# A change to a kernel

A Trainium2 kernel in Tile. Each change is traced through the code before it is run; then its result is given, and at the end why.

## The reference

~~~python
import numpy as np
import jax
import jax.numpy as jnp
def _softmax(x, axis=-1):
    return jax.nn.softmax(x, axis=axis)
def _gelu(x):
    return jax.nn.gelu(x, approximate=True)
def _silu(x):
    return jax.nn.silu(x)
def _sigmoid(x):
    return jax.nn.sigmoid(x)
def _layernorm(x, axis=-1, eps=1e-05):
    m = jnp.mean(x, axis=axis, keepdims=True)
    v = jnp.var(x, axis=axis, keepdims=True)
    return (x - m) / jnp.sqrt(v + eps)
def _scatter_add(tgt, idx, src, axis=0):
    return tgt.at[idx].add(src)
def _segment_sum(src, seg, n):
    return jax.ops.segment_sum(src, seg, n)
kernel_name = 'mk_adaln_d1_jaxref_r4_0a29e5'
def setup_inputs(seed: int=0):
    np.random.seed(seed)
    _w = jnp.asarray
    def _L0_attn_setup():
        import jax, jax.numpy as jnp
        import numpy as np
        B, C, L = (64, 128, 1024)
        key = jax.random.key(seed)
        x = jax.random.normal(key, (B, C, L), dtype=jnp.float32)
        return {'x': x}
    _L0_attn_in = _L0_attn_setup()
    def _L0_ffn_setup():
        import jax, jax.numpy as jnp
        import numpy as np
        D_MODEL = 1024
        D_FF = 2752
        key = jax.random.key(seed)
        k1, k2, k3, k4 = jax.random.split(key, 4)
        x = jax.random.normal(k1, (2, 512, D_MODEL), dtype=jnp.float32)
        W_gate = jax.random.normal(k2, (D_FF, D_MODEL), dtype=jnp.float32) * D_MODEL ** (-0.5)
        W_up = jax.random.normal(k3, (D_FF, D_MODEL), dtype=jnp.float32) * D_MODEL ** (-0.5)
        W_down = jax.random.normal(k4, (D_MODEL, D_FF), dtype=jnp.float32) * D_FF ** (-0.5)
        return {'x': x, 'W_gate': W_gate, 'W_up': W_up, 'W_down': W_down}
    _L0_ffn_in = _L0_ffn_setup()
    _L0_c = _w((lambda *s: np.random.randn(*s).astype(np.float32) * 0.05)(2, 1024))
    _L0_wmod = _w((lambda *s: np.random.randn(*s).astype(np.float32) * 0.05)(1024, 6 * 1024) * 1024 ** (-0.5))
    _d = {'L0_attn_x': _L0_attn_in['x'], 'L0_ffn_W_gate': _L0_ffn_in['W_gate'], 'L0_ffn_W_up': _L0_ffn_in['W_up'], 'L0_ffn_W_down': _L0_ffn_in['W_down'], 'L0_c': _L0_c, 'L0_wmod': _L0_wmod}
    _x0 = _d['L0_attn_x']
    _d['L0_attn_x'] = jax.random.normal(jax.random.fold_in(jax.random.key(seed), 1), (2, 2048, 1024), dtype=_x0.dtype)
    del _x0
    return _d
def reference(L0_attn_x, L0_ffn_W_gate, L0_ffn_W_up, L0_ffn_W_down, L0_c, L0_wmod):
    def _L0_attn_ref(x):
        import jax, jax.numpy as jnp
        import numpy as np
        B, C, L = (64, 128, 1024)
        b, c, l = x.shape
        q = jnp.transpose(x, (2, 0, 1))
        scale = jnp.asarray(c, x.dtype) ** 0.5
        scores = jnp.einsum('lnc,lmc->lnm', q, q) / scale
        prob = jax.nn.softmax(scores, axis=-1)
        msg = jnp.einsum('lnm,lmc->lnc', prob, q)
        return x + jnp.transpose(msg, (1, 2, 0))
    def _L0_ffn_ref(x, W_gate, W_up, W_down):
        import jax, jax.numpy as jnp
        import numpy as np
        D_MODEL = 1024
        D_FF = 2752
        out_shape = x.shape[:-1] + (W_down.shape[0],)
        xf = x.reshape(-1, x.shape[-1])
        up = jnp.einsum('td,fd->tf', xf, W_up)
        gate = jax.nn.silu(jnp.einsum('td,fd->tf', xf, W_gate))
        h = gate * up
        y = jnp.einsum('tf,df->td', h, W_down)
        return y.reshape(out_shape)
    x = L0_attn_x
    mod = (_silu(L0_c) @ L0_wmod).reshape(L0_c.shape[0], 6, 1, -1)
    sa, ca, ga, sb, cb, gb = (mod[:, 0], mod[:, 1], mod[:, 2], mod[:, 3], mod[:, 4], mod[:, 5])
    ga = (2 * (ga >= 0) - 1) * jnp.maximum(jnp.abs(ga), 0.25)
    gb = (2 * (gb >= 0) - 1) * jnp.maximum(jnp.abs(gb), 0.25)
    h = _layernorm(x, axis=-1) * (1 + ca) + sa
    x = x + ga * _L0_attn_ref(h)
    h = _layernorm(x, axis=-1) * (1 + cb) + sb
    x = x + gb * _L0_ffn_ref(h, L0_ffn_W_gate, L0_ffn_W_up, L0_ffn_W_down)
    return x
_drawn_inputs = setup_inputs
def setup_inputs(seed=0):
    import zlib
    import numpy as np
    out = dict(_drawn_inputs(seed))
    spreads = {}
    factors = {}
    for name, (base, spread) in spreads.items():
        noise = np.random.default_rng([zlib.crc32(name.encode()), seed]).standard_normal(out[name].shape)
        drawn = base * np.exp(spread * noise) if base else spread * noise
        out[name] = jnp.asarray(drawn.astype(out[name].dtype))
    for name, factor in factors.items():
        out[name] = (out[name] * factor).astype(out[name].dtype)
    return out
~~~

## The kernel

This version passes the check below. Parts that the changes do not touch are left out, as marked.

~~~python
from contextlib import ExitStack, contextmanager
import concourse.bass as bass
import concourse.tile as tile
from concourse import bass_isa, mybir
from concourse._compat import with_exitstack
F32 = mybir.dt.float32
F16 = mybir.dt.float16
I32 = mybir.dt.int32
AF = mybir.ActivationFunctionType
ALU = mybir.AluOpType
AX = mybir.AxisListType
PSUM = bass.MemoryType.PSUM
DRAM = bass.MemoryType.DRAM
P = 128
D = 1024
KB = D // P
# ... lines 17 to 23 left out
KH = KD // 2
TU = 256
# ... lines 26 to 41 left out
    (14, 5, False, (('+', 0, 0),)),
    (8, 2, False, (('-', 3, 3), ('-', 5, 5), ('s', 3),)),
    (0, 0, False, (('+', 1, 1),)),
    (16, 4, False, ()),
    (11, 5, True, (('+', 0, 0), ('-', 5, 5),)),
    (20, 4, False, (('-', 4, 4), ('h', 4, 3, 1, 0),)),
    (1, 2, False, (('-', 2, 2),)),
    (24, 1, False, (('+', 5, 5),)),
    (4, 5, True, (('c', 3),)),
    (23, 3, False, (('c', 4),)),
    (13, 2, False, (('-', 3, 3),)),
    (18, 5, False, (('+', 2, 2), ('s', 2),)),
    (21, 1, True, (('-', 3, 3), ('+', 4, 4), ('s', 3),)),
    (5, 3, False, ()),
    (15, 2, False, (('-', 0, 0), ('+', 4, 4), ('s', 0),)),
    (19, 3, False, (('-', 1, 1), ('h', 1, 0, 1, 1),)),
    (22, 0, False, (('+', 5, 5), ('r', 4, 4), ('h', 5, 2, 0, 0), ('h', 4, 3, 0, 1),)),
)
G_LEFT = (
    ('e', 13, 1, 1), ('e', 12, 4, 1), ('e', 17, 10, 1), ('o', 't', 12, '-', 0), ('e', 15, 't', 1),
    ('o', 0, 0, '+', 1), ('o', 12, 12, '-', 0), ('o', 't', 0, '-', 10), ('e', 2, 't', 1), ('o', 't', 12, '+', 9),
    ('e', 11, 't', 1), ('o', 't', 2, '-', 0), ('e', 21, 't', -1), ('o', 16, 10, '+', 11), ('e', 10, 16, -1),
    ('o', 16, 9, '-', 16), ('o', 10, 10, '+', 12), ('o', 't', 10, '-', 8), ('e', 14, 't', -1), ('o', 8, 0, '-', 8),
    ('o', 't', 8, '-', 9), ('e', 9, 't', -1), ('o', 9, 9, '-', 13), ('e', 24, 9, -1), ('o', 9, 9, '+', 15),
    ('o', 't', 9, '-', 11), ('e', 6, 't', -1), ('o', 0, 4, '+', 0), ('e', 3, 0, 1), ('o', 't', 0, '-', 16),
    ('e', 8, 't', -1), ('o', 't', 5, '+', 0), ('e', 16, 't', -1), ('o', 15, 15, '+', 16), ('o', 16, 1, '-', 16),
    ('e', 1, 16, 1), ('o', 13, 13, '-', 15), ('o', 15, 15, '+', 12), ('o', 't', 3, '+', 13), ('e', 18, 't', 1),
    ('o', 't', 13, '-', 7), ('e', 20, 't', -1), ('o', 't', 13, '-', 2), ('e', 7, 't', 1), ('o', 3, 3, '+', 2),
    ('o', 't', 3, '-', 16), ('e', 4, 't', 1), ('o', 7, 6, '+', 7), ('e', 25, 7, 1), ('o', 2, 2, '-', 14),
    ('e', 23, 2, -1), ('o', 6, 6, '+', 2), ('o', 't', 6, '-', 4), ('e', 5, 't', -1), ('o', 14, 14, '-', 7),
    ('o', 't', 15, '+', 14), ('e', 22, 't', 1), ('o', 14, 13, '-', 14), ('e', 0, 14, -1), ('o', 't', 5, '-', 14),
    ('e', 19, 't', -1),
)
G_RIGHT = (
    ('e', 9, 0), ('e', 24, 1), ('e', 16, 2), ('e', 19, 3), ('e', 23, 4), ('e', 25, 5), ('e', 26, 6), ('e', 4, 7),
    ('o', 't', 7, '-', 4), ('e', 7, 't'), ('o', 't', 4, '-', 5), ('e', 21, 't'), ('o', 5, 5, '-', 7), ('e', 5, 5),
    ('o', 5, 1, '+', 5), ('e', 12, 5), ('o', 't', 1, '-', 0), ('e', 14, 't'), ('o', 't', 6, '-', 7), ('e', 18, 't'),
    ('o', 8, 0, '-', 2), ('e', 8, 8), ('o', 't', 8, '-', 5), ('e', 3, 't'), ('o', 5, 0, '-', 5), ('e', 2, 5),
    ('o', 't', 8, '-', 6), ('e', 10, 't'), ('o', 2, 2, '+', 6), ('o', 6, 4, '-', 6), ('e', 6, 6),
    ('o', 't', 6, '+', 5), ('e', 17, 't'), ('o', 't', 8, '-', 7), ('e', 1, 't'), ('o', 7, 3, '+', 7), ('e', 20, 7),
    ('o', 't', 4, '-', 7), ('e', 0, 't'), ('o', 't', 2, '-', 7), ('e', 22, 't'), ('o', 't', 7, '-', 0),
    ('e', 11, 't'), ('o', 't', 7, '-', 1), ('e', 15, 't'), ('o', 1, 1, '-', 8), ('o', 't', 1, '-', 3),
    ('e', 13, 't'),
)
# ... lines 86 to 92 stand in the diff
    nc = tc.nc
    V, S, G, T, Q = nc.vector, nc.scalar, nc.gpsimd, nc.tensor, nc.sync
    const = ctx.enter_context(tc.tile_pool(name="const", bufs=1))
    small = ctx.enter_context(tc.tile_pool(name="small", bufs=2))
    tmp = ctx.enter_context(tc.tile_pool(name="tmp", bufs=2))
    evp = ctx.enter_context(tc.tile_pool(name="evp", bufs=2))
    wp = ctx.enter_context(tc.tile_pool(name="wp", bufs=5))
    dr = ctx.enter_context(tc.tile_pool(name="dr", bufs=1, space=DRAM))
    ps = ctx.enter_context(tc.tile_pool(name="ps", bufs=2, space=PSUM))
    def ct(shape, name, dt=F32):
        return const.tile(shape, dt, tag=name, name=name)
    big = ct([P, 3, KB * 2 * TU], "big")
    hbt = ct([P, 8 * 4 * TU], "hbt")
    H = ct([P, NF + 1, 2, TU], "H")
    rot = ct([P, 2 * KH * TU], "rot")
    mix = ct([P, 4 * D + 3 * 2 * TU], "mix")
    wt = mix[:, 0:2 * D].bitcast(F16).rearrange("p (a b c d) -> p a b c d", a=2, b=2, c=KB)
    hp = mix[:, 2 * D:3 * D].bitcast(F16).rearrange("p (a b c) -> p a b c", a=2, b=2)
    bct = ct([P, 2, 2, TU], "bct")
    rot16 = rot.bitcast(F16).rearrange("p (s h k c) -> p s h k c", s=2, h=2, k=KH)
    zt = big[:, 2].rearrange("p (k n c) -> p k n c", k=KB, n=2)
    made = [x[1] for x in G_RIGHT if x[0] == "e"]
    hb16 = hbt.bitcast(F16).rearrange("p (o h k c) -> p o h k c", o=16, h=2, k=2)
    rb16 = rot.bitcast(F16).rearrange("p (o h k c) -> p o h k c", o=10, h=2, k=2)
    hk16 = H[:, KD].rearrange("p n c -> p (n c)").bitcast(F16).rearrange("p (h k c) -> p h k c", h=2, k=2)
    homes = [hb16[:, i] for i in range(16)] + [rb16[:, i] for i in (5, 6, 7, 8, 9, 0, 1, 2, 3, 4)] + [hk16]
    def right_of(o):
        return homes[made.index(o)]
    def plain_of(k, n):
        return right_of(G_PLAIN[2 * k + n])
    def place(i):
        return mix[:, 3 * D + i * 2 * TU:3 * D + (i + 1) * 2 * TU]
    flat = lambda t: t.rearrange("p a b -> p (a b)")
    def xtile(u):
        return big[:, u % 2].rearrange("p (k n c) -> p k n c", k=KB, n=2)
    ident = ct([P, P], "ident")
    index = tmp.tile([P, P], F32, tag="acc", name="index", bufs=1)
    V.memset(index[:, 0:1], 0.0)
    one = ct([P, 1], "one")
    V.memset(one, 1.0)
    for n in (1, 2, 4, 8, 16, 32, 64):
        V.tensor_single_scalar(index[:, n:2 * n], index[:, 0:n], float(n), ALU.add)
    at_p = ps.tile([P, 1], F32, tag="st", name="at_p")
    T.matmul(at_p, index[0:1, :], one[0:1], start=True, stop=True)
# ... lines 137 to 139 left out
    V.memset(ones, 1.0 / D)
    pick = ct([P, 34], "pick")
    V.memset(pick, 0.0)
    V.memset(pick[:, 2:3], 1.0 / D)
# ... lines 144 to 160 left out
    def top(col):
        a = small.tile([P, 1], F32, tag="p2g", name="p2g", bufs=3)
# ... lines 163 to 171 left out
    def sumsq(src, col):
        n = src.shape[-1] * (src.shape[-2] if src.ndim > 2 else 1)
        j = evp.tile([P, D], BF16, tag="junk", name="junk", bufs=1) if n <= D else mix[:, 4 * D:].bitcast(BF16)
# ... lines 175 to 179 left out
    def rsqrt(dst, v, shape, pool, tag):
# ... lines 181 to 183 left out
        for o in range(0, n, P):
            V.reciprocal(dst[:, o:min(n, o + P)], s[:, o:min(n, o + P)])
        V.scalar_tensor_tensor(s, v, EPS, dst, ALU.add, ALU.mult)
        V.scalar_tensor_tensor(s, s, -0.5, dst, ALU.mult, ALU.mult)
        V.scalar_tensor_tensor(dst, s, 1.5, dst, ALU.add, ALU.mult)
# ... lines 189 to 198 left out
    craw = small.tile([P, KB, 2], F32, tag="craw", name="craw", bufs=1)
# ... lines 200 to 210 left out
    slots_x = [hbt[:, i * 2 * D:(i + 1) * 2 * D].rearrange("p (k c) -> p k c", k=2) for i in range(4)]
    slots.insert(3, mix[:, 0:2 * D].rearrange("p (k c) -> p k c", k=2))
    last_load = [None]
    def mod_load(j, kk, slots):
        wm = slots[kk % len(slots)]
        last_load[0] = Q.dma_start(wm, wmod[2 * kk * P:(2 * kk + 2) * P, j * D:(j + 1) * D].rearrange("(k p) e -> p k e", p=P))
# ... lines 217 to 224 left out
    def mod_row(j, pm, E=S):
        row = evp.tile([P, 512], F32, tag="ev", name=f"row{j}", bufs=3)
# ... lines 227 to 245 left out
    def mod_section(j, slots, tag):
        pm = ps.tile([P, 512], F32, tag=tag, name=f"pm{j}")
        for kk in range(KB // 2):
            mod_mul(pm, kk, mod_load(j, kk, slots))
            yield
# ... lines 251 to 257 left out
    hpf = mix[:, 2 * D:3 * D]
    xnat = [t.rearrange("p (c e) -> p c e", c=2) for r in (hbt, big[:, 1], rot)
            for t in (r[:, i * 2 * D:(i + 1) * 2 * D] for i in range(r.shape[-1] // (2 * D)))]
# ... lines 261 to 303 left out
    def z_of(E, s, n, c):
        src, dst = x_tiles(s)[n][:, c], z_tiles(s)[n][:, c]
        r, nb = toks[:, s, 0, n, c:c + 1], nbs[:, s % 2, n, c:c + 1]
        if E is S:
            S.activation(dst, src, AF.Identity, scale=r, bias=nb)
        else:
            E.tensor_scalar(dst, src, r, nb, ALU.mult, ALU.add)
# ... lines 311 to 323 left out
    def x_turned(dst, k, pz, E):
        d = dst[:, k].rearrange("p n (c t) -> p n c t", c=NC)
# ... lines 326 to 332 left out
    def square(s, n, c):
        zq = wp.tile([P, 2 * KH * P], F16, tag="w", name="zq").bitcast(F32)[:, 0:D]
# ... lines 335 to 395 left out
    dgu = {(p, i): dr.tile([P, 2 * min(2, NF - 2 * p) * 4 * P], F16, tag=f"dgu{p}_{i}", name=f"dgu{p}_{i}")
# ... lines 397 to 399 left out
    dq = {(q, j): dr.tile([P, 2 * NL], F16, tag=f"dq{q}_{j}", name=f"dq{q}_{j}") for q in range(NQ) for j in range(13)}
# ... lines 401 to 403 left out
    dwd = {(m, i): dr.tile([P, 2 * KH * P], F16, tag=f"dwd{m}_{i}", name=f"dwd{m}_{i}")
# ... lines 405 to 424 left out
    class Pair:
        def __init__(self, p, slots, base=None):
# ... lines 427 to 429 left out
            self.sq = small.tile([P, 4 if base is None else 2], F32, tag="sqp", name="sqp", bufs=3)
            self.w = {}
        def load(self, blocks=(0, 2, 3, 1)):
            for i in blocks:
                mark["load"] = Q.dma_start(self.q[i], gu_src(self.p)[:, i])
        def sums(self, i):
            sumsq(self.q[i], self.sq[:, i:i + 1])
        def sums_of_two(self, i):
            sumsq(self.base[:, 2 * i * self.n:2 * (i + 1) * self.n], self.sq[:, i:i + 1])
        def scale_start(self):
            c = small.tile([P, 1], F32, tag="sqc", name="sqc")
            V.tensor_reduce(c, self.sq, AX.X, ALU.max)
            return bound(c)
        def scale_end(self, pa):
            pow2_end(pa, self.s, inv_gu[:, self.p:self.p + 1])
        def scale(self):
            self.scale_end(laid_out(self.scale_start()))
        def scale_of_top(self, a):
            pow2_of(a, self.s, inv_gu[:, self.p:self.p + 1])
        def inv(self):
            V.tensor_scalar(inv_f[:, self.p:self.p + 1], inv_gu[:, self.p:self.p + 1], mods["inv_h"], None, ALU.mult)
        def block(self, i):
            w = self.w[i] = wtile(2 * self.n, "wq")
            split(w[:, 0:self.n], w[:, self.n:], self.q[i], self.s, on_pool=i % 2 == 1 and self.p == 1)
            self.store(i, w)
        def high(self, i, on_pool):
            w = self.w[i] = wtile(2 * self.n, "wq")
            high(w[:, 0:self.n], self.q[i], self.s, on_pool)
        def low(self, i):
            w = self.w[i]
            V.scalar_tensor_tensor(w[:, self.n:], self.q[i], self.s, w[:, 0:self.n], ALU.mult, ALU.subtract)
        def store(self, i, w):
            Q.dma_start(dgu[self.p, i], w)
    class Feed:
        def __init__(self, u):
            pairs_of = lambda p: [(dgu[p, i], 2 * min(2, NF - 2 * p) * 4 * P) for i in range(4)]
            self.items = [(dq[q, j], 2 * NL) for q in GROUPS[u] for j in range(13)]
            self.items += [x for p in as_is(u) for x in pairs_of(p)] + [(dgl, 2 * D)]
            self.w = []
            self.ahead()
        def ahead(self):
            while self.items and len(self.w) < AHEAD:
                src, n = self.items.pop(0)
                w = wtile(n, "wg")
                Q.dma_start(w, src)
                self.w.append(w)
        def take(self):
# ... lines 477 to 483 stand in the diff
    AHEAD = 4
    READY = 3
    def scales_of_groups():
        V.tensor_tensor(s_q[:, 0], s_gu[:, 0:NP:2], s_gu[:, 1:NP:2], ALU.min)
# ... lines 488 to 494 stand in the diff
        regs.append(more.pop(0))
        use = lambda x: [r for r in (x[1:3] + x[4:5] if x[0] == "o" else x[2:3]) if r != "t"]
        ends = {}
        for at, x in enumerate(G_LEFT):
            for r in use(x):
                if r < 16:
                    ends[r // 2] = at
        def load(q, i):
            pair, up = G_ROWS[i // 2]
            Q.dma_start(regions[i], gu_src(2 * q + pair)[:, 2 * up + i % 2])
        at_of = {r: i for i, (r, *_) in enumerate(G_STEPS)}
        starts = {}
        for at, x in enumerate(G_LEFT):
            for r in use(x):
                starts.setdefault(r // 2, at)
        for i in sorted(range(8), key=lambda i: starts[i]):
            load(groups[0], i)
        nt = ns = 0
        for q, nxt in zip(groups, groups[1:] + (None,)):
            last = None
            for at, x in enumerate(G_LEFT):
                reg = lambda r: last if r == "t" else regs[r]
                if x[0] == "o":
                    _, to, a, sign, b = x
                    if to == "t":
                        nt += 1
                        dst = more[nt % 3]
                    else:
                        dst = regs[to]
                    V.tensor_tensor(dst, reg(a), reg(b), ALU.add if sign == "+" else ALU.subtract)
                    if to == "t":
                        last = dst
                else:
                    _, r, src, sign = x
                    ns += 1
                    w = place(ns % 5).bitcast(F16).rearrange("p (h f c) -> p h f c", h=2, f=2)
                    s = s_q[:, int(sign < 0), q:q + 1]
                    split(w[:, 0], w[:, 1], reg(src), s)
                    j = at_of[r]
                    Q.dma_start(dq[q, j // 2][:, j % 2 * NL:(j % 2 + 1) * NL], w.rearrange("p h f c -> p (h f c)"))
                for i, e in ends.items():
                    if e == at and nxt is not None:
                        load(nxt, i)
                if x[0] == "e":
                    yield
    spare = hbt[:, KB * 2 * TU:]
    def four(base, n=D):
        return [base[:, i * n:(i + 1) * n] for i in range(4)]
    Hf = H.rearrange("p a n c -> p (a n c)")
    HT = 2 * TU
    PLACE = {2: spare, 3: mix[:, 0:4 * D], 4: Hf[:, 12 * HT:20 * HT], 5: mix[:, 0:4 * D], 6: Hf[:, 12 * HT:20 * HT],
             7: mix[:, 0:4 * D], 8: Hf[:, 14 * HT:22 * HT], 9: mix[:, 0:4 * D], 10: Hf[:, 18 * HT:22 * HT]}
    class Down:
        def __init__(self):
            n = self.n = KH * P
            self.q = [rot[:, i * n:(i + 1) * n] for i in range(4)]
            self.place = [spare[:, i * n:(i + 1) * n].bitcast(F16).rearrange("p (g h c) -> p g h c", g=2, h=2)
                          for i in range(3)]
            self.at, self.w = 0, {}
        def load(self, m, blocks):
            for i in blocks:
                Q.dma_start(self.q[i], wd[m][:, i])
        def sums(self, i):
            if i == 0:
                self.sq = small.tile([P, 2], F32, tag="sqd", name="sqd")
            sumsq(rot[:, 2 * i * self.n:2 * (i + 1) * self.n], self.sq[:, i:i + 1])
        def scale_start(self):
            c = small.tile([P, 1], F32, tag="sqc", name="sqc")
            V.tensor_reduce(c, self.sq, AX.X, ALU.max)
            return bound(c)
        def scale_of_top(self, m, a):
            pow2_of(a, s_wd, inv_wd[:, m:m + 1])
        def src(self, i):
            return self.q[{3: 1, 5: 0, 6: 3, 7: 2, **PLAIN}[i]].rearrange("p (g c) -> p g c", g=2)
        def highs(self, ids):
            for i in ids:
                self.w[i] = self.place[self.at % 3]
                self.at += 1
                high(self.w[i][:, :, 0], self.src(i), s_wd, False)
        def lows(self, m, ids):
            for i in ids:
                w = self.w.pop(i)
                V.scalar_tensor_tensor(w[:, :, 1], self.src(i), s_wd, w[:, :, 0], ALU.mult, ALU.subtract)
                Q.dma_start(dwd[m, i], w.rearrange("p g h c -> p (g h c)"))
    def prep_wd_last():
        r, r1 = [spare[:, i * D:(i + 1) * D] for i in range(2)]
# ... lines 581 to 583 left out
        yield
# ... lines 585 to 587 left out
        s = small.tile([P, 1], F32, tag="s_wl", name="s_wl", bufs=1)
        scale_of(sq, s, inv_wd[:, 4:5])
        V.tensor_scalar(gbt, mods[5], inv_wd[:, 4:5], None, ALU.mult)
        yield
# ... lines 592 to 595 left out
        yield
    class LeftOver:
        r = hpf
        def load(self):
            Q.dma_start(self.r, wgl)
# ... lines 601 to 605 left out
        def high(self, a):
# ... lines 607 to 609 left out
            w = self.w = wtile(2 * D, "wl0")
            high(w[:, 0:D], self.r, s, False)
        def low(self):
            V.scalar_tensor_tensor(self.w[:, D:], self.r, self.s, self.w[:, 0:D], ALU.mult, ALU.subtract)
            Q.dma_start(dgl, self.w)
    def mod_b_shift():
        mx = small.tile([P, 1], F32, tag="mx1", name="mx1", bufs=1)
# ... lines 617 to 637 left out
    def prep(u):
        xt, z = xtile(u), zt
        def load(q):
            Q.dma_start(xt[:, q:q + 2].rearrange("p k n c -> p (k n c)"), xT[u][:, q * 2 * TU:(q + 2) * 2 * TU])
        load(0)
# ... lines 643 to 647 left out
        for q in range(0, KB, 2):
            if q + 2 < KB:
                load(q + 2)
            for k in range(q, q + 2):
                V.tensor_tensor(zf[:, k], xf[:, k], nb[1], ALU.add)
                V.tensor_tensor(zf[:, k], zf[:, k], nb[0], ALU.mult)
                yield
        new_acc = lambda: tmp.tile([P, 2 * TU], F32, tag="acc", name="acc", bufs=1)
        def total(acc, name):
            t = tmp.tile([P, 2 * TU], F32, tag="o", name=name, bufs=3)
            G.partition_all_reduce(t, acc, P, bass_isa.ReduceOp.add)
            S.activation(t, t, AF.Copy, scale=1.0 / D)
            return t
        acc = new_acc()
        for q in range(KB):
            o = tmp.tile([P, 2, TU], F32, tag="o", name="o", bufs=3)
# ... lines 664 to 666 left out
            yield
# ... lines 668 to 670 left out
            yield
        mean = total(acc, "mean")
        yield
        acc = new_acc()
        for q in range(KB):
# ... lines 676 to 678 left out
            else:
                sq = tmp.tile([P, 2 * TU], F32, tag="o", name="sq", bufs=3)
                S.activation(sq, zf[:, q], AF.Square)
                E.tensor_tensor(acc, acc, sq, ALU.add)
            yield
        pv = total(acc, "var")
        yield
        r2 = tmp.tile([P, 2 * TU], F32, tag="r2", name="r2")
        rsqrt(r2, pv, [P, 2 * TU], tmp, "r2")
        yield
        r2 = r2.rearrange("p (n c) -> p n c", n=2)
        for n in range(2):
            for q in range(KB):
# ... lines 692 to 694 left out
                if q % 2:
                    yield
    class Second:
# ... lines 698 to 703 left out
        def load(self, q):
            Q.dma_start(self.x[:, q:q + 2].rearrange("p k n c -> p (k n c)"), xT[1][:, q * 2 * TU:(q + 2) * 2 * TU])
# ... lines 706 to 710 left out
        def y_start(self, qs):
            for q in qs:
                o = self.o[q] = tmp.tile([P, 2, TU], F32, tag="o", name="o", bufs=3)
                for n in range(2):
                    S.activation(o[:, n], zt[:, q, 0], AF.Identity, scale=alpha[:, n, 0, q:q + 1], bias=beta[:, n, q:q + 1])
        def y_end(self, qs):
            for q in qs:
                o = self.o.pop(q)
# ... lines 719 to 721 left out
                if q == 0:
                    self.acc = tmp.tile([P, 2 * TU], F32, tag="acc", name="acc", bufs=1)
                else:
                    V.tensor_tensor(self.acc, self.xf[:, 0] if q == 1 else self.acc, self.xf[:, q], ALU.add)
        def total(self, name):
            t = self.t = tmp.tile([P, 2 * TU], F32, tag="r2", name=name)
            G.partition_all_reduce(t, self.acc, P, bass_isa.ReduceOp.add)
        def mean(self):
            S.activation(self.t, self.t, AF.Copy, scale=1.0 / D)
# ... lines 731 to 733 left out
        def squares(self, qs):
            for q in qs:
                if q == 0:
                    sq = self.acc = tmp.tile([P, 2 * TU], F32, tag="acc", name="acc", bufs=1)
                else:
                    sq = self.o[q] = tmp.tile([P, 2 * TU], F32, tag="o", name="sq", bufs=3)
                S.activation(sq, self.zf[:, q], AF.Square)
        def add(self, qs):
            for q in qs:
                V.tensor_tensor(self.acc, self.acc, self.o.pop(q), ALU.add)
        def root(self):
            self.s = tmp.tile([P, 2 * TU], F32, tag="o", name="rs", bufs=3)
# ... lines 746 to 756 left out
        def rest(self):
            self.total("var")
            yield
            self.mean()
            self.root()
            self.r = tmp.tile([P, 2 * TU], F32, tag="r2", name="r2")
            yield
            for i in range(7):
                self.rsqrt(i)
                if i in (1, 3, 6):
                    yield
            for n in range(2):
                for q in range(KB):
# ... lines 770 to 772 left out
                    if q % 2:
                        yield
    def first_y(between):
# ... lines 776 to 778 left out
        out_tile = lambda: tmp.tile([P, 2, TU], F32, tag="o", name="o", bufs=3)
# ... lines 780 to 799 left out
        mean = evp.tile([P, 512], F32, tag="ev", name="mean", bufs=3)[:, 0:P]
# ... lines 801 to 809 left out
    def first_dev(pm, between):
        nb = 2 * TU // P
        pv = ps.tile([P, P], F32, tag="st", name="pvar")
        for q in range(KB):
            V.tensor_tensor(zf0[:, q], xf0[:, q], pm, ALU.subtract)
            sq = (evp.tile([P, 2, TU], F32, tag="ev", name="sqe", bufs=3).rearrange("p n c -> p (n c)") if q % 2 else
                  tmp.tile([P, 2 * TU], F32, tag="o", name="sq", bufs=3))
# ... lines 817 to 839 left out
    def right_gu(u):
        regs = [zt[:, 2 * k:2 * k + 2, n] for k in range(4) for n in range(2)]
        if u > 1:
            regs.append(tmp.tile([P, 2 * TU], F32, tag="acc", name="reg", bufs=1).rearrange("p (k c) -> p k c", k=2))
        last = None
        for x in G_RIGHT:
# ... lines 846 to 848 left out
            if x[0] == "o":
                _, to, a, sign, b = x
                dst = (tmp.tile([P, 2 * TU], F32, tag="o", name="sum", bufs=3).rearrange("p (k c) -> p k c", k=2)
                       if to == "t" else regs[to])
                V.tensor_tensor(dst, reg(a), reg(b), ALU.add if sign == "+" else ALU.subtract)
                if to == "t":
                    last = dst
            else:
# ... lines 857 to 859 left out
                yield
    hb0 = hbt[:, 0:KB * 2 * TU].bitcast(F16).rearrange("p (h k c) -> p h k c", h=2, k=KB)
    late = []
    def gu_plain(p, tick, asq):
# ... lines 864 to 867 left out
        for at, i in enumerate((0, 2, 1, 3) if p == 0 else range(4)):
            m, kh = i // 2, i % 2
            w = pairs[p].w.pop(i).rearrange("p (h f k c) -> p h f k c", h=2, f=nf, k=4)
            fkj = [(f, k, j) for f in range(nf) for k in range(4) for j in range(3)]
            if p == 0 and i < 3:
                fkj.sort(key=lambda t: (0, 1 if i == 2 else 3, 2)[t[2]])
# ... lines 874 to 877 left out
            if kh and m == 0:
                for f in range(nf):
                    pt["s", f] = evp.tile([P, 2, TU], F32, tag="ev", name="silp", bufs=3)
# ... lines 881 to 885 left out
            tick(at)
    def gu_as_is(p, take, asq, tick):
# ... lines 888 to 891 left out
        for i in range(4):
# ... lines 893 to 901 left out
            if kh:
                for f in range(nf):
                    if m == 0:
                        sil = evp.tile([P, 2, TU], F32, tag="ev", name="silp", bufs=3)
# ... lines 906 to 911 left out
    def run_gen(g):
        return next(g, 0) != 0
    gbw = ct([P, KB, 2], "gbw")
    gbt = ct([P, KB, 2], "gbt")
    def gu_group(q, take, asq, tick):
# ... lines 917 to 919 left out
        e.append(evp.tile([P, 2, TU], F32, tag="ev", name="e", bufs=3))
        for at, (r, a, first, reads) in enumerate(G_STEPS):
            if at % 2 == 0:
                w2 = take().rearrange("p (t h f k c) -> p t h f k c", t=2, h=2, f=2, k=2)
            w, right = w2[:, at % 2], right_of(G_OPERAND[r])
# ... lines 925 to 929 left out
            for x in reads:
# ... lines 931 to 934 left out
                elif x[0] == "h":
                    _, u, s, pair, n = x
                    p = 2 * q + pair
                    mark["vec"] = V.scalar_tensor_tensor(H[:, 2 * p:2 * p + 2, n], e[u], inv, e[s], ALU.mult, ALU.mult)
                else:
                    sign, src, dst = x
                    in0, in1 = (acc[a], e[src]) if sign == "r" else (e[src], acc[a])
                    mark["vec"] = V.tensor_tensor(e[dst], in0, in1, ALU.add if sign == "+" else ALU.subtract)
            tick(at)
        for p in (2 * q, 2 * q + 1):
            sumsq(H[:, 2 * p:2 * p + 2].rearrange("p f n c -> p (f n c)"), asq[:, p:p + 1])
    def gu_left_over(u, w, asq, between=lambda: None):
# ... lines 947 to 953 left out
                             stop=k == KB - 1 and j == 2, skip_group_check=True)
        between()
        inv = inv_f[:, NP + 1:NP + 2]
        sl = place(0).rearrange("p (n c) -> p n c", n=2)
        up = evp.tile([P, 2, TU], F32, tag="ev", name="up", bufs=3)
        S.activation(sl[0:FT], pl[0:FT], AF.Silu, scale=inv[0:FT])
        S.activation(up[0:FT], pl[FT:P], AF.Copy, scale=inv[FT:P])
        V.memset(asq[:, NP + 1:NP + 2], 0.0)
        V.tensor_tensor(H[0:FT, NF], up[0:FT], sl[0:FT], ALU.mult)
        sumsq(H[0:FT, NF].rearrange("p n c -> p (n c)"), asq[0:FT, NP + 1:NP + 2])
    def unit(u, side, nxt):
        xt = xtile(u)
        asq = small.tile([P, NP + 2], F32, tag="asq", name="asq")
        sc = [small.tile([P, 1], F32, tag=f"sA{i}", name=f"sA{i}") for i in range(2)]
        iv = [small.tile([P, 1], F32, tag=f"iA{i}", name=f"iA{i}") for i in range(2)]
        def close_scale(i, lo, hi):
            c = small.tile([P, 1], F32, tag="cm", name="cm")
            V.tensor_reduce(c, asq[:, lo:hi], AX.X, ALU.max)
            pow2_from_sumsq(c, sc[i], iv[i])
        hq = {(i, n): H[:, KH * i:KH * (i + 1), n] for i in range(2) for n in range(2)}
        b11, b12, b21, b22 = hq[0, 0], hq[0, 1], hq[1, 0], hq[1, 1]
        CH = ((0, 4), (4, 7), (7, 10))
        def right_dn(si):
            i = DN_STEPS[si][1]
            dst = rot16[:, si % 2]
            for lo, hi in CH:
                c = lambda t: t[:, lo:hi]
                if i == 5:
                    V.tensor_tensor(c(b11), c(b12), c(b11), ALU.subtract)
                if i == 6:
                    V.tensor_tensor(c(b11), c(b22), c(b11), ALU.subtract)
                if i == 7:
                    V.tensor_tensor(c(b12), c(b22), c(b12), ALU.subtract)
                if i == 4:
                    V.tensor_tensor(c(b21), c(b21), c(b11), ALU.subtract)
                src = c({1: b11, 5: b11, 6: b11, 2: b21, 7: b12, 3: b22, 4: b21}[i])
                mark["lo", si] = split(dst[:, 0, lo:hi], dst[:, 1, lo:hi], src, sc[0])
                mark["hi", si] = mark["hi"]
        wd_last = prep_wd_last()
        taken = 0
        def tick(at=None, more=True):
            nonlocal taken
            taken += 1
            if "vec" not in mark:
# ... lines 998 to 1004 stand in the diff
        at_build = None
        if u == 0:
            for p in range(NP + 1):
                def tick(i):
                    if p == 0:
                        first_tick(i)
                    else:
                        later_tick(p, i, asq, sc[0], iv[0], lambda: right_dn(0))
                gu_plain(p, tick, asq)
        else:
            feed = feeds.pop(u)
# ... lines 1016 to 1022 stand in the diff
                for _ in at_build[0]:
                    pass
                at_build = None
            close_scale(0, 0, NP)
            gu_as_is(NP, feed.take, asq, lambda: tick(more=u == 1))
        if u == 0:
            gu_left_over(u, left.w, asq, between=beside_left_over)
            in_text.close()
            in_order.close()
            side = second.rest()
        else:
            right_dn(0)
            gu_left_over(u, feed.take(), asq)
        close_scale(1, NP, NP + 2)
        @contextmanager
        def behind(si):
            with tc.issue_after(mark["lo", si].ins), tc.issue_after(mark["hi", si].ins):
                yield
        if u == 0:
            with behind(0):
                for m in range(KB):
                    V.tensor_scalar(gbw[:, m], mods[5][:, m], inv_wd[:, m % 4:m % 4 + 1], None, ALU.mult)
                next(wd_last)
        cA = small.tile([P, KB, 2], F32, tag="cA", name="cA")
        cB = small.tile([P, KB, 2], F32, tag="cB", name="cB")
        V.tensor_scalar(cA, gbw, iv[0], None, ALU.mult)
        if u:
            V.tensor_scalar(cB, gbt, iv[1], None, ALU.mult)
        acc = {(a, h): ps.tile([P, 2, TU], F32, tag=a, name=f"d{a}{h}") for a in "XYZ" for h in range(2)}
        def add_to(a, h, j, m, n):
            V.scalar_tensor_tensor(xt[:, m, n], acc[a, h][:, j], cA[:, m, n:n + 1], xt[:, m, n], ALU.mult, ALU.add)
        TO = {0: ("12", "21", "22"), 1: ("22",), 2: ("12",), 3: ("11",), 4: ("22",), 5: ("12",), 6: ("21",)}
        seen = set()
        for si, (a, i) in enumerate(DN_STEPS):
            if si + 1 < 7:
                right_dn(si + 1)
            else:
                for f in range(2):
                    n = FT if f else P
                    split(hp[0:n, f, 0], hp[0:n, f, 1], H[0:n, KD + f].rearrange("p n c -> p (n c)"), sc[1][0:n])
                S.copy(hp[FT:P, 1, 0], hp[0:FT, 1, 1])
            for mm in range(4):
                h, j = mm // 2, mm % 2
                w = wtile(2 * KH * P, f"wd{i}_{mm}")
                Q.dma_start(w, dwd[mm, i])
                w = w.rearrange("p (g h k c) -> p g h k c", g=2, h=2, k=KH // 2)
                for k in range(KH):
                    for jj, (wa, ha) in enumerate(PARTS):
                        T.matmul(acc[a, h][:, j], w[:, k // 5, wa, k % 5], rot16[:, si % 2, ha, k], start=(a, h) not in seen,
                                 stop=k == KH - 1 and jj == 2, skip_group_check=True)
                        seen.add((a, h))
            for h in range(2):
                for to in TO[si]:
                    for j in range(2):
                        add_to(a, h, j, 2 * h + j + 4 * (to[0] == "2"), int(to[1] == "2"))
            if u == 0 and si < 2:
                with behind(si + 1):
                    next(wd_last)
                    if si == 0:
# ... lines 1082 to 1087 stand in the diff
                        for _ in range(5):
                            run_gen(side)
                if si == READY:
                    for _ in side:
                        pass
                if si >= READY:
                    with behind(READY):
                        for _ in range((5, 6, 5, 5)[si - READY]):
                            run_gen(nxt)
        if nxt is not None:
            feeds[u + 1] = Feed(u + 1)
        for m in range(KB):
            pB = ps.tile([P, 2 * TU], F32, tag="XZ"[m % 2], name="pB")
            for i, (k, wa, ha) in enumerate(LAST):
                T.matmul(pB, wt[:, k, wa, m, :], hp[:, k, ha, :], start=i == 0, stop=i == len(LAST) - 1)
            for n in range(2):
                V.scalar_tensor_tensor(xt[:, m, n], pB[:, n * TU:(n + 1) * TU], cB[:, m, n:n + 1], xt[:, m, n],
                                       ALU.mult, ALU.add)
            if nxt is not None:
                run_gen(nxt)
            if nxt is None and m > 3:
                Q.dma_start(out[u][:, m:m + 1], xt[:, m:m + 1].rearrange("p m n c -> p m (n c)"))
            elif m % 2:
                Q.dma_start(out[u][:, m - 1:m + 1], xt[:, m - 1:m + 1].rearrange("p m n c -> p m (n c)"))
    def first_tick(i):
        if i == 0:
            for k, b in enumerate((0, 2, 1, 3)):
                pairs[0].store(b, first_w[b])
                second.load(2 * k)
        if i == 1:
            w5.append(mod_load(5, 3, slots[5:6]))
        if i == 2:
            pairs[1].scale_end(laid_out(bounds[1]))
            pairs[1].inv()
            for b in range(2):
                pairs[1].block(b)
            late.pop(0)()
        if i == 3:
            for b in range(2, 4):
                pairs[1].block(b)
            for b in range(2):
                pairs[2].sums_of_two(b)
            top(epst)
        if i > 1:
            steps_of(5, w5, (i - 2,))
    T_WD = {9 * m + 4: m for m in range(4)}
    LOADS = {}
    SUMS = {4 * q - 7 + b: ((q, b),) for q in range(3, NP) for b in range(2)} | {34: ((NP, 0), (NP, 1))}
    for q in (4, 5, 6, 7, 9):
        LOADS.update({4 * (q - 3) + b + 1: (q, (b,)) for b in range(4)})
    LOADS.update({21: (8, (3,)), 22: (8, (0,)), 23: (8, (1,)), 24: (8, (2,)),
                  31: (10, (0, 1)), 32: (10, (2, 3))})
    Z = {4: (0, 1), 5: (2, 3), 6: (4, 5), 7: (6, 7)}
    Y0 = {7: (0,), 8: (1,), 9: (2,), 14: (3,), 15: (4,), 16: (5,), 17: (6,), 18: (7,)}
    Y1 = {8: (0,), 9: (1,), 14: (2,), 15: (3,), 16: (4,), 17: (5,), 18: (6,), 23: (7,)}
    SUB = {26: (0, 1), 27: (2,), 32: (3, 4), 33: (5,), 34: (6,), 35: (7,)}
    SQ = {27: (0, 1), 28: (2,), 33: (3, 4), 34: (5,), 35: (6,), 36: (7,)}
    ADD = {28: (1,), 32: (2,), 34: (3, 4), 35: (5,), 36: (6,), 37: (7,)}
    def load_of(q, bs):
        if q not in pairs:
            pairs[q] = Pair(q, None, PLACE[q])
        pairs[q].load(bs)
    def later_tick(p, i, asq, s_h, inv_h, right):
# ... lines 1151 to 1155 left out
        if t == 4:
            down.load(0, range(4))
        elif t in T_WD:
            down.load(T_WD[t], (0,))
# ... lines 1160 to 1170 left out
        if asqs and (i == 3 or t == 40):
            asqs.pop()()
# ... lines 1173 to 1175 left out
        if 4 < t <= 4 * NP:
# ... lines 1177 to 1180 left out
            if t == 35:
                left.load()
# ... lines 1183 to 1202 left out
        second.squares(SQ.get(t, ()))
        if t == 38:
            left.sums()
        if t == 39:
            tops["left"] = top(left.scale_start())
        if t == 40:
            left.high(tops.pop("left"))
        if t == 41:
            left.low()
        if t == 6:
            row_of(5)
        if t == 8:
            mod_put(5, pts[5])
            gate(mods[5])
        if t == 41:
            c = small.tile([P, 1], F32, tag="cm", name="cm")
            V.tensor_reduce(c, asq[:, 0:NP], AX.X, ALU.max)
            tops["h"] = top(bound(c))
        if t == 42:
            pow2_of(tops.pop("h"), s_h, inv_h)
        if t == 43:
            right()
        if i == 1:
            late.pop(0)()
        if t == 4:
            pairs[2].scale_of_top(tops.pop(2))
            pairs[2].inv()
        if i == 3 and p + 2 <= NP:
            pairs[p + 2].scale_of_top(tops.pop(p + 2))
            pairs[p + 2].inv()
        for d, m in wd_at:
            if d == 5:
                down.scale_of_top(m, tops.pop("wd"))
        if t in T_WD and t > 4:
            down.load(T_WD[t], (1, 2, 3))
        if t in (4, 5):
            steps_of(5, w5, (t - 2,))
        if t == 7:
            turn_of(5)
    def beside_left_over():
        for f in late:
            f()
    tops = {}
    w5 = []
# ... lines 1247 to 1252 stand in the diff
    in_order.enter_context(tc.manual_schedule(engines={mybir.EngineType.SP}))
    in_text = ExitStack()
    in_text.enter_context(tc.manual_schedule(engines={getattr(mybir.EngineType, e) for e in ENGINES}))
    for g in range(4):
        x_load(g)
    w0, w1 = [mod_load(0, kk, slots[0:4]) for kk in range(2)], []
    stats(0, 0)
    stats(0, 1)
    for k in range(KB):
        x_turned(xtile(0), k, x_turn(x_tiles(0), k), S)
    root(0)
    pms, rows, pts = {}, {}, {}
    def steps_of(j, ws, kks):
        if 0 in kks:
            pms[j] = ps.tile([P, 512], F32, tag="st" if j in (0, 1, 5) else "Z", name=f"pm{j}")
        for kk in kks:
            mod_mul(pms[j], kk, ws[kk])
    def row_of(j, E=S):
        rows[j] = mod_row(j, pms[j], E)
    def turn_of(j):
        pts[j] = mod_turn(j, rows[j], "st" if j in (0, 1, 5) else "Z")
    for g in range(NU - 1):
        def between():
            if g == 2:
                steps_of(0, w0, (2, 3))
            if g == 5:
                steps_of(1, w1, (0, 1))
        x_step(g, between)
        if g + 4 < NU:
            x_load(g + 4)
        if g == 0:
            w0 += [mod_load(0, kk, slots[0:4]) for kk in (2, 3)]
        if g == 1:
            steps_of(0, w0, (0, 1))
        if g in (2, 3):
            w1 += [mod_load(1, kk, slots[0:4]) for kk in (2 * g - 4, 2 * g - 3)]
        if g == 3:
            row_of(0)
        if g == 4:
            turn_of(0)
    w2 = [mod_load(2, kk, slots_x) for kk in range(4)]
    last_step(NU - 1, lambda: steps_of(1, w1, (2, 3)))
    w3 = [mod_load(3, kk, slots[0:4]) for kk in range(4)]
    row_of(1, V)
# ... lines 1297 to 1320 left out
    row = evp.tile([P, 512], F32, tag="ev", name="srow", bufs=3)
    S.copy(row, sums_ps)
    dummy = small.tile([P, 1], F32, tag="dum", name="dum", bufs=1)
# ... lines 1324 to 1329 left out
    for i, (t, f) in enumerate(((Sz[:, :, 0], a1[:, :, 0]), (Sz[:, :, 1], a1[:, :, 1]), (Zz[:, 0, 0], aa[:, 0, 0]),
                                (Zz[:, 1, 1], aa[:, 1, 1]), (Zz[:, 0, 1], aa[:, 0, 1]), (Zz[:, 1, 0], aa[:, 1, 0]))):
        j = min(i, 4)
        V.scalar_tensor_tensor(hk(t), pq[:, :, 2 * j:2 * j + 2], float(D), hk(f), ALU.mult, ALU.mult)
# ... lines 1334 to 1348 left out
    pairs[0].load()
# ... lines 1350 to 1360 left out
    pairs[1] = Pair(1, four(rot))
    pairs[1].load()
# ... lines 1363 to 1378 left out
    pairs[2].load()
# ... lines 1380 to 1382 left out
    pairs[3].load(range(4))
    rs = evp.tile([P, 512], F32, tag="ev", name="rs", bufs=3)[:, 0:P]
# ... lines 1385 to 1431 left out
def layouts(L0_attn_x, L0_ffn_W_gate, L0_ffn_W_up, L0_ffn_W_down, L0_c, L0_wmod):
# ... lines 1433 to 1442 left out
    wgl = A(np.concatenate([w[n:].reshape(FT, KB, P).transpose(2, 1, 0) for w in (gate, up)], axis=2).reshape(P, D))
    dT = down.T
    d6 = dT[:KD * P].reshape(2, KH, P, 2, 4, P).transpose(4, 2, 3, 0, 1, 5)
    return dict(
# ... lines 1447 to 1452 left out
        wd20=A(dT[KD * P:n].reshape(P, D)),
        wd21=A(dT[n:].reshape(FT, D)),
# ... lines 1455 to 1457 left out
def kernel(**inputs):
# ... lines 1459 to 1472 left out
    return np.ascontiguousarray(o.reshape(2, NTOK, D))
~~~

## The check

Each version is built for the chip and then run in the instruction-level simulator with its race detector on. The run must end, and the outputs must be finite and agree with the reference within bounds. A version can fail by a data race, a semaphore race, a deadlock, NaN or inf, wrong values, a read of memory that it has not written, or a refusal by the build. The simulator fills memory that was never written with NaN and refuses most reads of bytes that still belong to an earlier tile. Tile gives a tile its slot at its first write; tiles of one tag take their slots in the order in which the code first writes them, while other ready work may be reordered; a deadlock over slots is found when the kernel is built. The race detector takes semaphore waits and drains, with what follows from them, as order. Queue order serves between TensorE's matmuls and transposes, except in the row-tile case below; on another engine it does not order a compute instruction's write after an earlier compute instruction's read, whatever the distance. It also counts as data races, when nothing orders them, two engines on one PSUM bank and 32-partition quadrant, reads included; two matmuls from different row tiles of one tiling mode into one bank and quadrant; and two Pool instructions in which different Q7 cores both read or both write the same 16 partitions, the cores being counted from each operand's start partition. A wait on an engine's compute instruction covers its earlier compute instructions. Most reads of SBUF or PSUM bytes last written under another tensor's name are refused, padding included.

## Change 1, to the kernel above

~~~diff
--- before.py
+++ after.py
@@ -86,7 +86,7 @@
 G_OPERAND = (0, 1, 2, 3, 4, 5, 6, 7, 8, 9, 10, 11, 12, 13, 14, 15, 16, 17, 18, 19, 6, 5, 20, 21, 22, 23)
 G_PLAIN = (9, 24, 16, 19, 23, 25, 26, 4)
 G_ROWS = ((0, 0), (1, 1), (1, 0), (0, 1))
-G_PIECES = ((0, 1, 2, 5, 6, 9, 15, 16, 19, 20), (3, 7, 12, 17, 18, 22, 25))
+G_PIECES = ((0, 1, 2, 5, 9, 13, 16, 19), (3, 7, 12, 17, 18, 22, 25))
 PARTS = ((0, 0), (0, 1), (1, 0))
 @with_exitstack
 def adaln_kernel(ctx, tc, x, xT, wgp, wg20, wgl, wd, wd20, wd21, wmod, cT, out, nunits=NU):
@@ -477,7 +477,7 @@
             w = self.w.pop(0)
             self.ahead()
             return w
-    MADE = {1: (0, 1, 2), 2: (3, 4)}
+    MADE = {1: (0, 1, 2, 3), 2: (4,)}
     GROUPS = {u: tuple(q for v in range(1, u) for q in MADE.get(v, ())) for u in range(NU)}
     def as_is(u):
         return [2 * q + i for q in range(NQ) if q not in GROUPS[u] for i in range(2)] + [NP]
@@ -488,7 +488,8 @@
         V.tensor_single_scalar(s_q[:, 1], s_q[:, 0], -1.0, ALU.mult)
         V.tensor_tensor(inv_q, inv_f[:, 0:NP:2], inv_f[:, 1:NP:2], ALU.max)
     def build(groups):
-        regions = [spare[:, i * D:(i + 1) * D] for i in range(4)] + [rot[:, i * D:(i + 1) * D] for i in range(4)]
+        regions = [t[:, i * D:(i + 1) * D] for t, i in ((spare, 2), (rot, 0), (spare, 3), (rot, 1), (rot, 2), (spare, 0),
+                                                        (spare, 1), (rot, 3))]
         halves = lambda t: [t[:, i * 2 * TU:(i + 1) * 2 * TU].rearrange("p (f c) -> p f c", f=2) for i in range(2)]
         regs = [t.rearrange("p (f h c) -> p f h c", f=2, h=2)[:, :, h] for t in regions for h in range(2)]
         more = halves(rot[:, 4 * D:5 * D]) + halves(hpf)
@@ -998,7 +999,7 @@
                 return
             with tc.issue_after(mark["vec"].ins), tc.issue_after(mark["act"].ins):
                 if at_build is not None:
-                    for _ in range(at_build[1]):
+                    for _ in range(at_build[1] + taken % 2 * (u == 1)):
                         run_gen(at_build[0])
                 if more and (at in G_PIECES[u > 2] or at is None and u == 1 and taken % 4):
                     run_gen(side)
@@ -1016,7 +1017,7 @@
             for q in GROUPS[u]:
                 gu_group(q, feed.take, asq, tick)
             if u in MADE:
-                at_build = build(MADE[u]), {1: 2, 2: 4}[u]
+                at_build = builds.pop(u) if u in builds else build(MADE[u]), {1: 2, 2: 4}[u]
             for p in as_is(u)[:-1]:
                 gu_as_is(p, feed.take, asq, tick)
             if at_build is not None:
@@ -1082,6 +1083,12 @@
                         V.tensor_scalar(cB, gbt, iv[1], None, ALU.mult)
                     else:
                         scales_of_groups()
+            if u == 0 and si == READY:
+                builds[1] = build(MADE[1])
+            if u == 0 and READY < si < 6:
+                with behind(si + 1):
+                    for _ in range(3):
+                        run_gen(builds[1])
             if nxt is not None:
                 if si < READY:
                     with behind(si + 1):
@@ -1247,6 +1254,7 @@
     asqs = []
     down, left, second = Down(), LeftOver(), Second()
     feeds = {}
+    builds = {}
     bounds = {}
     pairs = {0: Pair(0, four(H[:, 12:20].rearrange("p a n c -> p (a n c)")))}
     in_order = ExitStack()
~~~

### Trace

1. The diff, hunk by hunk.
 - `G_PIECES[0]` loses 6, 15, 20 and gains 13. It touches only at which `at` values `side` is advanced in units 1 and 2.
 - `MADE` becomes `{1: (0, 1, 2, 3), 2: (4,)}`. It touches `GROUPS`, `as_is`, the `Feed` items and the `dq` tiles.
 - `regions` in `build` is reordered: spare 2, rot 0, spare 3, rot 1, rot 2, spare 0, spare 1, rot 3. It touches `hbt` and `rot`.
 - `tick` adds one advance of the build on odd `taken` in unit 1.
 - `at_build` takes `builds.pop(u)` when present.
 - In the down loop of unit 0, `builds[1]` is created at `si == READY`, then advanced three times at each `READY < si < 6`. It touches `spare`, `rot`, `hpf`, `place(...)` and `dq`.
 - `builds = {}` is added next to `feeds`.

2. Groups and feeds. `GROUPS[1]` is `()`, because `range(1, 1)` is empty. `GROUPS[2]` is (0, 1, 2, 3) and `GROUPS[3]` is (0, 1, 2, 3, 4). `Feed(1)` therefore takes no `dq`. Is group 3 finished before `Feed(2)` reads `dq[3, j]`? `for _ in at_build[0]: pass` drains the generator in unit 1, before the down loop, and `Feed(2)` is made after that loop. Each group stores into all 13 `dq` tiles: `j = at_of[r]` fills `dq[q, j // 2]` half by half for 26 steps. This closes.

3. Names and scales. `builds` is assigned in the kernel body beside `feeds`; `unit` resolves it when called, as it does `feeds`. `split` in the build needs `s_q`. `scales_of_groups()` sits in the `else` of `if si == 0` under `u == 0 and si < 2`, so it is traced at si = 1, before si = 4. This closes.

4. When does the early build first execute code? `build` contains `yield`, so `builds[1] = build(MADE[1])` at si = 3 runs nothing. The first `run_gen(builds[1])` is at si = 4, after that step's matmuls and `add_to` calls. On this first advance the body reaches
 `for i in sorted(range(8), key=lambda i: starts[i]): load(groups[0], i)`
 before any yield. All eight loads are traced there; the sort changes only their order, and no load is held back until its region is free.

5. Which bytes do the loads write? Each `regions[i]` is D = 1024 fp32 wide, matching `2 * min(2, ...) * 4 * P` = 2048 fp16 of one block, whose source is 1024 fp32. Four of them are rot[0:1024], [1024:2048], [2048:3072] and [3072:4096]. The reorder only permutes this set: rot[0:4096] is still covered in full. The other four cover spare[0:4096].

6. Who owns `rot` at that moment? `rot` has `2 * KH * TU` columns. `CH` ends at 10 and `rot[:, 4 * D:5 * D]` ends at 5120, so KH = 10 and the width is 5120. `rot16` is a bitcast of the same tile, shaped (s=2, h=2, k=10, c=256):
 - s = 0: fp32 columns 0 to 2560.
 - s = 1: 2560 to 5120, with h = 0 at 2560 to 3840 and h = 1 at 3840 to 5120.

7. Down loop of unit 0 by hand.
 - si = 0: `right_dn(1)` writes s = 1; the matmuls read s = 0.
 - si = 3: `right_dn(4)` writes s = 0; the matmuls read s = 1.
 - si = 4: `right_dn(5)` writes s = 1; the matmuls read s = 0; then the build's loads write rot[0:4096].
 - si = 5: `right_dn(6)` writes s = 0; the matmuls read `rot16[:, 1, ha, k]`.
 - si = 6: the matmuls read s = 0.

8. Suspicion: do the si = 4 loads destroy the s = 1 operand before si = 5 reads it? Regions rot 2 (2048:3072) and rot 3 (3072:4096) overlap s = 1 at 2560 to 4096. That is all of h = 0, the high halves for k = 0..9, plus 256 columns of h = 1. The write by `right_dn(5)` comes earlier in the text, the DMA writes follow, and the si = 5 matmuls come last. Nothing between the loads and those matmuls rewrites s = 1, since `right_dn(6)` writes `rot16[:, 0]`. Dependencies follow text order, so the matmuls wait for the DMA and read its data.

9. Could `behind(si + 1)` save it? `with tc.issue_after(mark["lo", si].ins), ...` adds edges behind the split of step 5, on the engines of those splits. It places the build's work on those engines after the operand is written, not after it is read. The suspicion stands.

10. What do the matmuls see? The region holds fp32 gate and up weights, read as fp16 by `T.matmul(acc[a, h][:, j], w[...], rot16[:, si % 2, ha, k], ...)`. The low 16 bits of a normally drawn fp32 weight are close to uniform, and an fp16 with exponent field 31 is inf or NaN, about one in 32 of those half-words. The slice has 128 × 1536 fp32 words, so thousands of such values occur. `DN_STEPS[5]` runs them through four column blocks, the contraction spreads them over all output partitions, and `add_to` adds the PSUM result into `xt`, which is stored to `out[0]`.

11. The build's own steps at si = 4 also write in this area. `more = halves(rot[:, 4 * D:5 * D]) + halves(hpf)` puts register 16 at rot[4096:4608] and one temporary at rot[4608:5120], both inside s = 1, h = 1. Their sums have arbitrary low bits too. In-place sums such as `('o', 0, 0, '+', 1)` leave fp32 data, not the split operand.

12. The opposite direction: at si = 5 `right_dn(6)` writes rot[0:2560] over rot 0, rot 1 and half of rot 2, which hold group 0's pending blocks. Later `V.tensor_tensor(dst, reg(a), reg(b), ...)` reads fp16 pairs as fp32, so the `dq[0, ...]` tiles still to be stored are wrong as well, and unit 2 is spoilt.

13. `hpf` is mix[2D:3D], the bytes of `hp`. At si = 6 `split(hp[...])` writes them, and the build resumes only in unit 1. The temporaries are consumed by the `e` that follows them, so a pause after an `e` leaves none live. `place` starts at mix column 3D, beyond `wt` (0:2D) and `hp`. This closes.

14. `spare`: `prep_wd_last` uses spare 0 and 1, and its last printed advances are at si = 0 and 1, before si = 4. `Down` finished with its places in the gate-and-up phase. The printed lines show no conflict.

15. Order and build questions: the new instructions are the DMA, Vector and split forms the build already uses, on SBUF and DRAM tiles. `in_order.close()` ran before the down loop, so the fixed SP order no longer applies. All overlapping accesses go through the one `rot` tile, whose dependencies Tile orders, so the overwrite is an ordered one rather than a race. No slot cycle appears, since `rot`, `hbt` and `mix` are single tiles and the added `split` calls bring no visible new pool tag.

16. Weighing: the overwrite of `rot16[:, 1]` at si = 4, read at si = 5, is certain on every schedule and met in unit 0. The damaged `dq` of group 0 comes later. Because raw fp32 bits are taken as fp16, the first symptom should be NaN or inf in `acc` and then `xt`, rather than finite errors. The forecast is a failure by non-finite values.

Verdict before the run: it produces NaN or inf (chance of passing: 3 in 100).

### Result

The version produced NaN or inf.

~~~text
NonfiniteError: rot_78 has 494 nan elements, 1.507568359375%
~~~

## Trying a fix

Steps 8 and 10 found it: `rot_78` is `rot`, and 494 of 32768, a 128 by 256 fp16 operand, is 1.5076%, near the 1/64 expected from low half-words. The repair must keep early advances off `rot`, register 9 and the third temporary included, until step 6's matmuls are traced.

~~~diff
--- before.py
+++ after.py
@@ -509,5 +509,6 @@
             for r in use(x):
                 starts.setdefault(r // 2, at)
-        for i in sorted(range(8), key=lambda i: starts[i]):
+        order = sorted(range(8), key=lambda i: starts[i])
+        for i in order[:4]:
             load(groups[0], i)
         nt = ns = 0
@@ -515,4 +516,7 @@
             last = None
             for at, x in enumerate(G_LEFT):
+                if q == groups[0] and at == starts[order[4]]:
+                    for i in order[4:]:
+                        load(q, i)
                 reg = lambda r: last if r == "t" else regs[r]
                 if x[0] == "o":
@@ -1088,5 +1092,5 @@
             if u == 0 and READY < si < 6:
                 with behind(si + 1):
-                    for _ in range(3):
+                    for _ in range(7 - si):
                         run_gen(builds[1])
             if nxt is not None:
~~~

The first four loads fill only `spare`. Five advances, three and two, stop after `('e', 2, 't', 1)`; their two temporaries lie in `hpf`, dead before `hp` is written. Entry 9 of `G_LEFT` loads the `rot` regions when unit 1 resumes, after all down matmuls. The remaining risk is an unprinted user of `spare` or the `place` bytes between the advances, for instance in `right_gu(1)`; the printed lines suggest none, so a pass is likely. Chance of passing: 82 in 100.

The patched version passed the check.

The pass confirms that `spare`, `place` and `hpf` can carry five advances beside the down loop. It cures the fault and keeps most of the early build. It gives up the sixth advance and the early `rot` loads; the split load order also reaches unit 2's build, which had no fault. The try asked for more than is needed of rot[2560:5120]: its last readers in unit 0 are the matmuls of si = 5, so the third temporary, at rot[4608:5120], would do no harm in an advance traced after them. Register 9 is what rules out the sixth advance there, since half of it lies in rot[2304:2560], which `right_dn(6)` writes. The forecast on `right_gu(1)` leaned on left-out lines. No hunk was tested alone, and the patched version was not run on a chip.

## Why change 1 failed

The rule comes from the code: Tile orders overlapping accesses to `rot` as the text gives them, so a later write replaces the operand that a still later matmul reads, without any race. Before the change `build` first ran in unit 1, after all of unit 0's matmuls, and was drained before `right_dn(0)`. A chip would multiply the same bytes; harm there follows from the code (not run).

The trace in hindsight. Step 8 decided it.

Step 1 is false in that the `G_PIECES` hunk touches unit 1: `GROUPS[1]` is empty, and `gu_as_is` calls its tick without an `at`, so the entry acts only in unit 2. This has no part in the failure.

Step 11 is false: "The build's own steps at si = 4 also write in this area". The three advances there reach only `('e', 13, 1, 1)`, `('e', 12, 4, 1)` and `('e', 17, 10, 1)`, whose sources lie in `spare`; no `'o'` entry runs, so only the loads damage `rot16[:, 1]`.

Step 16 is false in "the first symptom should be NaN or inf in `acc` and then `xt`": the message names rot, the operand itself.

Step 12's second fault, the damaged group 0 blocks, was not reached by the message. The patched version does not have it, since its `rot` loads come after the down loop.

To carry over. When a generator is started earlier, list every byte that its early advances write, the loads before the first yield and the temporaries included. Compare them with what the surrounding code still reads before it rewrites them, here the other half of a double buffer. Compare them also with what that code writes before the generator has used its own data.
